# DLRM tower: reassigning PSUM banks across the three MLP layers and moving the row numbers of the one-hot compare into PSUM

A Trainium2 kernel in raw Bass, reviewed for correctness before it was run.

## The reference

~~~python
import numpy as np
import jax
import jax.numpy as jnp
def _softmax(x, axis=-1):
    return jax.nn.softmax(x, axis=axis)
def _gelu(x):
    return jax.nn.gelu(x, approximate=True)
def _silu(x):
    return jax.nn.silu(x)
def _sigmoid(x):
    return jax.nn.sigmoid(x)
def _layernorm(x, axis=-1, eps=1e-05):
    m = jnp.mean(x, axis=axis, keepdims=True)
    v = jnp.var(x, axis=axis, keepdims=True)
    return (x - m) / jnp.sqrt(v + eps)
def _scatter_add(tgt, idx, src, axis=0):
    return tgt.at[idx].add(src)
def _segment_sum(src, seg, n):
    return jax.ops.segment_sum(src, seg, n)
kernel_name = 'mk_dlrm_tower_d1_rec_r8_e22437'
def setup_inputs(seed: int=0):
    np.random.seed(seed)
    _w = jnp.asarray
    def _rec_inputs():
        import jax
        import jax.numpy as jnp
        _tk = jax.random.key(seed)
        ids = jnp.stack([jax.random.randint(jax.random.fold_in(_tk, 200 + f), (2048,), 0, v, jnp.int32) for f, v in enumerate([12500, 12500, 1250, 125000, 12500, 12500, 1250, 12500, 1000, 1000, 1000, 1000, 12500, 1250, 12500, 1000, 1000, 1000, 1000, 1000, 12500, 12500, 1250, 1000, 1000, 1000])], axis=1)
        tbl_0 = 0.05 * jax.random.normal(jax.random.fold_in(_tk, 500 + 0), (12500, 128), jnp.float32)
        tbl_1 = 0.05 * jax.random.normal(jax.random.fold_in(_tk, 500 + 1), (12500, 128), jnp.float32)
        tbl_2 = 0.05 * jax.random.normal(jax.random.fold_in(_tk, 500 + 2), (1250, 128), jnp.float32)
        tbl_3 = 0.05 * jax.random.normal(jax.random.fold_in(_tk, 500 + 3), (125000, 128), jnp.float32)
        tbl_4 = 0.05 * jax.random.normal(jax.random.fold_in(_tk, 500 + 4), (12500, 128), jnp.float32)
        tbl_5 = 0.05 * jax.random.normal(jax.random.fold_in(_tk, 500 + 5), (12500, 128), jnp.float32)
        tbl_6 = 0.05 * jax.random.normal(jax.random.fold_in(_tk, 500 + 6), (1250, 128), jnp.float32)
        tbl_7 = 0.05 * jax.random.normal(jax.random.fold_in(_tk, 500 + 7), (12500, 128), jnp.float32)
        tbl_8 = 0.05 * jax.random.normal(jax.random.fold_in(_tk, 500 + 8), (1000, 128), jnp.float32)
        tbl_9 = 0.05 * jax.random.normal(jax.random.fold_in(_tk, 500 + 9), (1000, 128), jnp.float32)
        tbl_10 = 0.05 * jax.random.normal(jax.random.fold_in(_tk, 500 + 10), (1000, 128), jnp.float32)
        tbl_11 = 0.05 * jax.random.normal(jax.random.fold_in(_tk, 500 + 11), (1000, 128), jnp.float32)
        tbl_12 = 0.05 * jax.random.normal(jax.random.fold_in(_tk, 500 + 12), (12500, 128), jnp.float32)
        tbl_13 = 0.05 * jax.random.normal(jax.random.fold_in(_tk, 500 + 13), (1250, 128), jnp.float32)
        tbl_14 = 0.05 * jax.random.normal(jax.random.fold_in(_tk, 500 + 14), (12500, 128), jnp.float32)
        tbl_15 = 0.05 * jax.random.normal(jax.random.fold_in(_tk, 500 + 15), (1000, 128), jnp.float32)
        tbl_16 = 0.05 * jax.random.normal(jax.random.fold_in(_tk, 500 + 16), (1000, 128), jnp.float32)
        tbl_17 = 0.05 * jax.random.normal(jax.random.fold_in(_tk, 500 + 17), (1000, 128), jnp.float32)
        tbl_18 = 0.05 * jax.random.normal(jax.random.fold_in(_tk, 500 + 18), (1000, 128), jnp.float32)
        tbl_19 = 0.05 * jax.random.normal(jax.random.fold_in(_tk, 500 + 19), (1000, 128), jnp.float32)
        tbl_20 = 0.05 * jax.random.normal(jax.random.fold_in(_tk, 500 + 20), (12500, 128), jnp.float32)
        tbl_21 = 0.05 * jax.random.normal(jax.random.fold_in(_tk, 500 + 21), (12500, 128), jnp.float32)
        tbl_22 = 0.05 * jax.random.normal(jax.random.fold_in(_tk, 500 + 22), (1250, 128), jnp.float32)
        tbl_23 = 0.05 * jax.random.normal(jax.random.fold_in(_tk, 500 + 23), (1000, 128), jnp.float32)
        tbl_24 = 0.05 * jax.random.normal(jax.random.fold_in(_tk, 500 + 24), (1000, 128), jnp.float32)
        tbl_25 = 0.05 * jax.random.normal(jax.random.fold_in(_tk, 500 + 25), (1000, 128), jnp.float32)
        _rk = jax.random.fold_in(_tk, 7)
        r_dense_features = -0.000520686 + 1.00062 * jax.random.normal(jax.random.fold_in(_rk, 101), (2048, 128), jnp.float32)
        W_top1 = 0.0405887 * jax.random.normal(jax.random.fold_in(_tk, 801), (607, 512), jnp.float32)
        W_top2 = 0.0441942 * jax.random.normal(jax.random.fold_in(_tk, 802), (512, 256), jnp.float32)
        W_top3 = 0.0625 * jax.random.normal(jax.random.fold_in(_tk, 803), (256, 1), jnp.float32)
        b_top1 = jnp.zeros((512,), jnp.float32)
        b_top2 = jnp.zeros((256,), jnp.float32)
        return (r_dense_features, ids, tbl_0, tbl_1, tbl_2, tbl_3, tbl_4, tbl_5, tbl_6, tbl_7, tbl_8, tbl_9, tbl_10, tbl_11, tbl_12, tbl_13, tbl_14, tbl_15, tbl_16, tbl_17, tbl_18, tbl_19, tbl_20, tbl_21, tbl_22, tbl_23, tbl_24, tbl_25, W_top1, b_top1, W_top2, b_top2, W_top3)
    r_dense_features, ids, tbl_0, tbl_1, tbl_2, tbl_3, tbl_4, tbl_5, tbl_6, tbl_7, tbl_8, tbl_9, tbl_10, tbl_11, tbl_12, tbl_13, tbl_14, tbl_15, tbl_16, tbl_17, tbl_18, tbl_19, tbl_20, tbl_21, tbl_22, tbl_23, tbl_24, tbl_25, W_top1, b_top1, W_top2, b_top2, W_top3 = _rec_inputs()
    def _L0_rec_setup():
        import jax, jax.numpy as jnp
        import numpy as np
        F = 26
        N = F + 1
        _TRIU_I, _TRIU_J = np.triu_indices(N, k=1)
        key = jax.random.key(seed)
        k1, k2 = jax.random.split(key)
        B, D = (2048, 128)
        dense_features = jax.random.normal(k1, (B, D), dtype=jnp.float32)
        sparse_features = jax.random.normal(k2, (B, F, D), dtype=jnp.float32)
        return {'dense_features': dense_features, 'sparse_features': sparse_features}
    _L0_rec_all = _L0_rec_setup()
    _L0_rec_in = {k: v for k, v in _L0_rec_all.items() if k in ()}
    del _L0_rec_all
    return {'r_dense_features': r_dense_features, 'ids': ids, 'tbl_0': tbl_0, 'tbl_1': tbl_1, 'tbl_2': tbl_2, 'tbl_3': tbl_3, 'tbl_4': tbl_4, 'tbl_5': tbl_5, 'tbl_6': tbl_6, 'tbl_7': tbl_7, 'tbl_8': tbl_8, 'tbl_9': tbl_9, 'tbl_10': tbl_10, 'tbl_11': tbl_11, 'tbl_12': tbl_12, 'tbl_13': tbl_13, 'tbl_14': tbl_14, 'tbl_15': tbl_15, 'tbl_16': tbl_16, 'tbl_17': tbl_17, 'tbl_18': tbl_18, 'tbl_19': tbl_19, 'tbl_20': tbl_20, 'tbl_21': tbl_21, 'tbl_22': tbl_22, 'tbl_23': tbl_23, 'tbl_24': tbl_24, 'tbl_25': tbl_25, 'W_top1': W_top1, 'b_top1': b_top1, 'W_top2': W_top2, 'b_top2': b_top2, 'W_top3': W_top3}
def reference(r_dense_features, ids, tbl_0, tbl_1, tbl_2, tbl_3, tbl_4, tbl_5, tbl_6, tbl_7, tbl_8, tbl_9, tbl_10, tbl_11, tbl_12, tbl_13, tbl_14, tbl_15, tbl_16, tbl_17, tbl_18, tbl_19, tbl_20, tbl_21, tbl_22, tbl_23, tbl_24, tbl_25, W_top1, b_top1, W_top2, b_top2, W_top3):
    import jax
    import jax.numpy as jnp
    def _L0_rec_ref(dense_features, sparse_features):
        import jax, jax.numpy as jnp
        import numpy as np
        F = 26
        N = F + 1
        _TRIU_I, _TRIU_J = np.triu_indices(N, k=1)
        combined = jnp.concatenate([dense_features[:, None, :], sparse_features], axis=1)
        interactions = jnp.einsum('bnd,bmd->bnm', combined, combined)
        interactions_flat = interactions[:, _TRIU_I, _TRIU_J]
        return jnp.concatenate([dense_features, interactions_flat], axis=1)
    e = jnp.stack([tbl_0[ids[:, 0]], tbl_1[ids[:, 1]], tbl_2[ids[:, 2]], tbl_3[ids[:, 3]], tbl_4[ids[:, 4]], tbl_5[ids[:, 5]], tbl_6[ids[:, 6]], tbl_7[ids[:, 7]], tbl_8[ids[:, 8]], tbl_9[ids[:, 9]], tbl_10[ids[:, 10]], tbl_11[ids[:, 11]], tbl_12[ids[:, 12]], tbl_13[ids[:, 13]], tbl_14[ids[:, 14]], tbl_15[ids[:, 15]], tbl_16[ids[:, 16]], tbl_17[ids[:, 17]], tbl_18[ids[:, 18]], tbl_19[ids[:, 19]], tbl_20[ids[:, 20]], tbl_21[ids[:, 21]], tbl_22[ids[:, 22]], tbl_23[ids[:, 23]], tbl_24[ids[:, 24]], tbl_25[ids[:, 25]]], axis=1)
    z = _L0_rec_ref(r_dense_features, e)
    z = z.reshape(z.shape[0], -1)
    h = jnp.concatenate([z, r_dense_features], axis=1)
    h = jnp.maximum(h @ W_top1 + b_top1, 0.0)
    h = jnp.maximum(h @ W_top2 + b_top2, 0.0)
    y = h @ W_top3
    return y
_drawn_inputs = setup_inputs
def setup_inputs(seed=0):
    import zlib
    import numpy as np
    out = dict(_drawn_inputs(seed))
    spreads = {'b_top1': (0.0, 0.1), 'b_top2': (0.0, 0.1)}
    factors = {}
    for name, (base, spread) in spreads.items():
        noise = np.random.default_rng([zlib.crc32(name.encode()), seed]).standard_normal(out[name].shape)
        drawn = base * np.exp(spread * noise) if base else spread * noise
        out[name] = jnp.asarray(drawn.astype(out[name].dtype))
    for name, factor in factors.items():
        out[name] = (out[name] * factor).astype(out[name].dtype)
    return out
~~~

## The kernel before

This version passed the check below.

~~~python
import numpy as np
import concourse.bass as bass
from concourse import mybir
from contextlib import ExitStack
P = 128
D = 128
TABLES = 26
FEATURES = TABLES + 1
SLOT = 28
LOOKED = [8, 9, 10, 11, 15, 16, 17, 18]
GATHERED = [k for k in range(TABLES) if k not in LOOKED]
LOOKS = len(LOOKED)
HALF = LOOKS // 2
EARLY = 2
STAGED = LOOKS - 2
PARTS = 8
GROUP_OF = 4
GROUPS = -(-len(GATHERED) // GROUP_OF)
STEPS = 2
AT_LAYER = [1, 2, 3]
IN_QUADRANT = P // STEPS // 4
SHIFTS = (FEATURES - 1) // 2
WRAPS = FEATURES - SHIFTS
CHUNK_I = 9
CHUNKS = FEATURES // CHUNK_I
CHUNK_ROWS = CHUNK_I * SHIFTS
BANK = 512
H1 = 512
H2 = 256
L1 = H1 // P
L2 = H2 // P
def tables_of(group):
    return GATHERED[group * GROUP_OF:(group + 1) * GROUP_OF]
def runs_of(some_tables):
    runs = []
    for n, k in enumerate(some_tables):
        if runs and runs[-1][1] + runs[-1][2] == k:
            runs[-1][2] += 1
        else:
            runs.append([n, k, 1])
    return runs
def looks_after(m, u, group):
    looks = [(m + 1, r) for r in range(HALF)] if u else [(m, r) for r in range(HALF, LOOKS)]
    if isinstance(m, int) and m + u == 0:
        looks = [(0, r) for r in range(EARLY, LOOKS)]
        return [look for n, look in enumerate(looks) if n * GROUPS // len(looks) == group]
    return [look for n, look in enumerate(looks) if n * (GROUPS - 1) // len(looks) == group]
def build(nc, dense_t, index_rows, look_ids_rows, tables, w1_dense, w1_pairs, b1, w2, b2, w3, y):
    fp32, fp32r, int32 = mybir.dt.float32, mybir.dt.float32r, mybir.dt.int32
    ALU = mybir.AluOpType
    ACT = mybir.ActivationFunctionType
    batch = dense_t.shape[1]
    tiles = batch // P
    assert batch % (2 * P) == 0 and tiles >= 6
    look_rows = tables[LOOKED[0]].shape[0] // PARTS
    assert all(tables[k].shape[0] == look_rows * PARTS for k in LOOKED)
    assert look_rows <= P and look_rows * PARTS <= 4096 and 2 <= LOOKS <= 8 and LOOKS % 2 == 0
    assert FEATURES < 32 and batch <= FEATURES * P
    ctx = ExitStack()
    with ctx:
        def sbuf(name, shape, dt=fp32):
            return ctx.enter_context(nc.sbuf_tensor(name, shape, dt))
        def psum(name, shape):
            return ctx.enter_context(nc.psum_tensor(name, shape, fp32))
        def sem(name):
            return ctx.enter_context(nc.semaphore(name))
        rows = [sbuf(f"rows{u}", [P, len(GATHERED), D]) for u in range(2)]
        index = sbuf("index", [P, tiles, TABLES], int32)
        turned = sbuf("turned", [D, 2, P, SLOT])
        grams = [sbuf(f"grams{u}", [P, FEATURES, P]) for u in range(2)]
        pairs = [sbuf(f"pairs{u}", [P, CHUNKS, P]) for u in range(2)]
        hidden1 = sbuf("hidden1", [P, L1, P])
        hidden2 = sbuf("hidden2", [P, L2, P])
        y_row = grams[0][32:33].rearrange("p a b -> p (a b)")[:, 0:batch]
        dense_sb = sbuf("dense_sb", [D, batch])
        identity = sbuf("identity", [P, P])
        look_ids = sbuf("look_ids", [P, LOOKS, 2 * P], int32)
        row_number = sbuf("row_number", [P, PARTS], int32)
        table_high = sbuf("table_high", [P, LOOKS, PARTS, D], fp32r)
        table_low = sbuf("table_low", [P, LOOKS, PARTS, D], fp32r)
        looked_sb = sbuf("looked_sb", [D, STAGED, 2 * P])
        match = [sbuf(f"match{b}", [P, PARTS, 2 * P], fp32r) for b in range(2)]
        w1_dense_two = sbuf("w1_dense_two", [D, 2, H1])
        w1_dense_sum = w1_dense_two[:, 0, :]
        w1_pairs_sb = sbuf("w1_pairs_sb", [CHUNK_ROWS, CHUNKS, H1])
        w2_sb = sbuf("w2_sb", [P, L1, H2])
        w3_sb = sbuf("w3_sb", [P, L2])
        b1_sb = sbuf("b1_sb", [P, L1])
        b2_sb = sbuf("b2_sb", [P, L2])
        scratch = [nc.dram_tensor(f"scratch{u}", (FEATURES, FEATURES + SHIFTS, P), fp32).ap() for u in range(2)]
        def raw_table(n):
            place = turned[0:look_rows, 1] if n < 2 else grams[(n - 2) // 3][0:look_rows]
            at = (n if n < 2 else (n - 2) % 3) * PARTS * D
            return place.rearrange("p a b -> p (a b)")[:, at:at + PARTS * D]
        turn_ps = [psum(f"turn_ps{b}", [P, BANK]) for b in range(2)]
        gram_ps = [psum(f"gram_ps{b}", [P, BANK]) for b in range(2)]
        layer1_ps = [psum(f"layer1_ps{h}", [P, L1 // 2, P]) for h in range(2)]
        layer23_ps = psum("layer23_ps", [P, BANK // P, P])
        layer2_ps = layer23_ps[:, 0:L2, :]
        layer3_ps = layer23_ps[0:1, L2, :]
        look_ps = psum("look_ps", [P, BANK])
        index_in = sem("index_in")
        look_ids_in = [sem(f"look_ids_in{h}") for h in range(2)]
        raw_table_in = [sem(f"raw_table_in{n}") for n in range(LOOKS)]
        dense_in = sem("dense_in")
        weights_in = sem("weights_in")
        gathered = [[sem(f"gathered{u}_{g}") for g in range(GROUPS)] for u in range(2)]
        tiles_opened = sem("tiles_opened")
        zeroed = sem("zeroed")
        identity_made = sem("identity_made")
        row_numbers_made = sem("row_numbers_made")
        tables_high = sem("tables_high")
        tables_split = sem("tables_split")
        weights_summed = sem("weights_summed")
        turn_done = [sem(f"turn_done{u}") for u in range(2)]
        turned_dve = sem("turned_dve")
        turned_act = sem("turned_act")
        match_ready = sem("match_ready")
        look_done = sem("look_done")
        looked = sem("looked")
        unpacked = sem("unpacked")
        gram_done = sem("gram_done")
        grams_dve = sem("grams_dve")
        grams_act = sem("grams_act")
        scratch_in = [sem(f"scratch_in{u}") for u in range(2)]
        wraps_in = [sem(f"wraps_in{u}") for u in range(2)]
        pairs_in = [sem(f"pairs_in{u}") for u in range(2)]
        layer1_done = sem("layer1_done")
        hidden1_ready = sem("hidden1_ready")
        layer2_done = sem("layer2_done")
        hidden2_ready = sem("hidden2_ready")
        layer3_done = sem("layer3_done")
        y_copied = sem("y_copied")
        y_stored = sem("y_stored")
        READS = CHUNKS * 16
        def after(eng, sem, count):
            if not isinstance(count, int) or count > 0:
                eng.wait_ge(sem, count)
        def bank_of(u, group):
            return (GROUPS * u + group) % 2
        def groups_in_bank(bank, m, u, group):
            return GROUPS * m + (GROUPS * u + group + 1 - bank) // 2
        def next_look(m, r):
            return (m, r + 1) if r + 1 < LOOKS else (m + 1, 0)
        def has_next(m, r):
            return not (isinstance(m, int) and (m, r) == (tiles // 2 - 1, LOOKS - 1))
        block = ctx.enter_context(nc.Block())
        @block.sync
        def _(sp):
            def known(value):
                return value if isinstance(value, int) else sp.snap(sp.to_reg(value))
            def load_look_ids(m, h):
                row, matched = (known(v) for v in (2 * m + h, LOOKS * (m - 1) + HALF * (h + 1)))
                after(sp, match_ready, matched)
                sp.dma_start(look_ids[:, HALF * h:HALF * (h + 1), :].rearrange("p n s -> p (n s)"),
                             look_ids_rows[bass.ds(row, 1)].broadcast_to([P, HALF * 2 * P])).then_inc(
                                 look_ids_in[h], 16)
            def repack(m, u):
                t = 2 * m + u
                copied, reads, written, layer1s = (
                    known(v) for v in (STEPS * (t + 1), READS * m, 16 * (m + 1), 2 * (t - 1)))
                sp.wait_ge(grams_dve, copied)
                sp.wait_ge(grams_act, copied)
                after(sp, pairs_in[u], reads)
                sp.dma_start(scratch[u][:, 0:FEATURES, :], grams[u][0:FEATURES]).then_inc(scratch_in[u], 16)
                sp.dma_start(scratch[u][WRAPS:, FEATURES:, :],
                             grams[u][WRAPS:FEATURES, 0:SHIFTS, :]).then_inc(wraps_in[u], 16)
                after(sp, layer1_done, layer1s)
                width = FEATURES + SHIFTS
                for c in range(CHUNKS):
                    if c == 0:
                        sp.wait_ge(scratch_in[u], written)
                    if (c + 1) * CHUNK_I > WRAPS >= c * CHUNK_I:
                        sp.wait_ge(wraps_in[u], written)
                    first = c * CHUNK_I * (width + 1) + 1
                    skewed = bass.AP(scratch[u].tensor, first * P, [[(width + 1) * P, CHUNK_I], [P, SHIFTS], [1, P]])
                    sp.dma_start(pairs[u][0:CHUNK_ROWS, c, :], skewed).then_inc(pairs_in[u], 16)
            sp.dma_start(index[:].rearrange("p t k -> p (t k)"), index_rows).then_inc(index_in, 16)
            load_look_ids(0, 0)
            load_look_ids(0, 1)
            for n, k in enumerate(LOOKED):
                sp.dma_start(raw_table(n), tables[k].rearrange("(p c) d -> p (c d)", c=PARTS)).then_inc(
                    raw_table_in[n], 16)
            sp.wait_ge(raw_table_in[LOOKS - 1], 16)
            sp.dma_start(dense_sb[:], dense_t).then_inc(dense_in, 16)
            sp.dma_start(w1_dense_two[:], w1_dense).then_inc(weights_in, 16)
            sp.dma_start(w1_pairs_sb[:], w1_pairs).then_inc(weights_in, 16)
            sp.dma_start(b1_sb[:], b1).then_inc(weights_in, 16)
            sp.dma_start(w2_sb[:], w2).then_inc(weights_in, 16)
            sp.dma_start(b2_sb[:], b2).then_inc(weights_in, 16)
            sp.dma_start(w3_sb[:], w3).then_inc(weights_in, 16)
            load_look_ids(1, 0)
            def step(m, u, more_ids=True):
                if more_ids:
                    load_look_ids(m + u, 1 - u)
                repack(m - 1, u)
            last_m = tiles // 2 - 1
            step(1, 0)
            step(1, 1)
            with sp.Fori(2, last_m) as m:
                step(m, 0)
                step(m, 1)
            step(last_m, 0)
            step(last_m, 1, more_ids=False)
            for u in range(2):
                repack(last_m, u)
            sp.wait_ge(y_copied, tiles + 1)
            sp.dma_start(y, y_row).then_inc(y_stored, 16)
            sp.wait_ge(y_stored, 16)
        @block.gpsimd
        def _(pool):
            def gather_tile(m, u):
                after(pool, turn_done[u], GROUPS * m)
                pool.sem_inc(tiles_opened, 1)
                for group in range(GROUPS):
                    for n, k in enumerate(tables_of(group)):
                        pool.indirect_dma_start(
                            out=rows[u][:, group * GROUP_OF + n, :], out_offset=None, in_=tables[k],
                            in_offset=bass.IndirectOffsetOnAxis(ap=index[:, 2 * m + u, k:k + 1], axis=0),
                        ).then_inc(gathered[u][group], 16)
            nc.gpsimd.memset(identity[:], 0.0).then_inc(zeroed, 1)
            pool.wait_ge(zeroed, 1)
            nc.gpsimd.affine_select(out=identity[:], in_=identity[:], compare_op=ALU.not_equal, fill=1.0,
                                    base=0, pattern=[[-1, P]], channel_multiplier=1).then_inc(identity_made, 1)
            nc.gpsimd.iota(row_number[:], pattern=[[1, PARTS]], base=0,
                           channel_multiplier=PARTS).then_inc(row_numbers_made, 1)
            pool.wait_ge(index_in, 16)
            for m in range(tiles // 2):
                gather_tile(m, 0)
                gather_tile(m, 1)
        @block.tensor
        def _(pe):
            def turn(m, u, group):
                bank = bank_of(u, group)
                after(pe, (turned_dve, turned_act)[bank], groups_in_bank(bank, m, u, group))
                ks = tables_of(group)
                pe.wait_ge(gathered[u][group], 16 * len(ks) * (m + 1))
                for n in range(len(ks)):
                    last = nc.tensor.transpose(turn_ps[bank][:, n * P:(n + 1) * P],
                                               rows[u][:, group * GROUP_OF + n, :], identity[:])
                last.then_inc(turn_done[u], 1)
            def look(m, r):
                if isinstance(m, int) and m == 0:
                    pe.wait_ge(tables_split, r + 1)
                pe.wait_ge(match_ready, LOOKS * m + r + 1)
                after(pe, looked, LOOKS * m + r)
                for c in range(PARTS):
                    for part in (table_high, table_low):
                        last = nc.tensor.matmul(look_ps[:, 0:2 * P], part[0:look_rows, r, c, :],
                                                match[r % 2][0:look_rows, c, :],
                                                start=(c == 0 and part is table_high),
                                                stop=(c == PARTS - 1 and part is table_low))
                last.then_inc(look_done, 1)
            def gram(m, u, step):
                t = 2 * m + u
                if step == 0:
                    pe.wait_ge(turned_dve, groups_in_bank(0, m, u, GROUPS))
                    pe.wait_ge(turned_act, groups_in_bank(1, m, u, GROUPS))
                    pe.wait_ge(unpacked, m + 1)
                    pe.wait_ge(looked, LOOKS * (m + 1))
                after(pe, grams_dve, STEPS * t + step - 1)
                after(pe, grams_act, STEPS * t + step - 1)
                for x in range(IN_QUADRANT):
                    for s in range(4):
                        of_sample = turned[:, u, (step * 4 + s) * IN_QUADRANT + x, 0:FEATURES]
                        last = nc.tensor.matmul(
                            gram_ps[step][s * 32:s * 32 + FEATURES, x * FEATURES:(x + 1) * FEATURES],
                            of_sample, of_sample, start=True, stop=True)
                last.then_inc(gram_done, 1)
            def layer1(m, u):
                pe.wait_ge(pairs_in[u], READS * (m + 1))
                for o in range(L1):
                    nc.tensor.matmul(layer1_ps[o // 2][:, o % 2, :], w1_dense_sum[:, o * P:(o + 1) * P],
                                     dense_sb[:, bass.ts(2 * m + u, P)], start=True, stop=False)
                    for c in range(CHUNKS):
                        last = nc.tensor.matmul(layer1_ps[o // 2][:, o % 2, :], w1_pairs_sb[:, c, o * P:(o + 1) * P],
                                                pairs[u][0:CHUNK_ROWS, c, :],
                                                start=False, stop=(c == CHUNKS - 1))
                    if o % 2 == 1:
                        last.then_inc(layer1_done, 1)
            def layer2(m, u):
                t = 2 * m + u
                pe.wait_ge(hidden1_ready, t + 1)
                pe.wait_ge(y_copied, t + 1)
                for o in range(L2):
                    for c in range(L1):
                        last = nc.tensor.matmul(layer2_ps[:, o, :], w2_sb[:, c, o * P:(o + 1) * P],
                                                hidden1[:, c, :], start=(c == 0), stop=(c == L1 - 1))
                last.then_inc(layer2_done, 1)
            def layer3(m, u):
                pe.wait_ge(hidden2_ready, 2 * m + u + 1)
                for c in range(L2):
                    last = nc.tensor.matmul(layer3_ps, w3_sb[:, c:c + 1], hidden2[:, c, :],
                                            start=(c == 0), stop=(c == L2 - 1))
                last.then_inc(layer3_done, 1)
            def tile(m, u, grams=True, layers=True, looks=True, last=False):
                gm = m - 1 + u
                for group in range(GROUPS):
                    turn(m, u, group)
                    if looks:
                        for look_of in looks_after(m, u, group):
                            look(*look_of)
                    if grams and group < STEPS:
                        gram(gm, 1 - u, group)
                    if layers and group == AT_LAYER[0]:
                        layer1(m - 1, u)
                    if layers and group == AT_LAYER[1] and not last:
                        layer2(m - 1, u)
                    if layers and group == AT_LAYER[2] and not last:
                        layer3(m - 1, u)
            pe.wait_ge(identity_made, 1)
            for r in range(EARLY):
                look(0, r)
            tile(0, 0, grams=False, layers=False)
            tile(0, 1, layers=False)
            pe.wait_ge(weights_summed, 1)
            pe.wait_ge(dense_in, 16)
            last_m = tiles // 2 - 1
            with pe.Fori(1, last_m) as m:
                tile(m, 0)
                tile(m, 1)
            tile(last_m, 0)
            tile(last_m, 1, looks=False, last=True)
            layer2(last_m - 1, 1)
            for step in range(STEPS):
                gram(last_m, 1, step)
            layer1(last_m, 0)
            layer3(last_m - 1, 1)
            layer2(last_m, 0)
            layer1(last_m, 1)
            layer3(last_m, 0)
            layer2(last_m, 1)
            layer3(last_m, 1)
        def take_turned(eng, copy, done, m, u, group):
            eng.wait_ge(turn_done[u], GROUPS * m + group + 1)
            bank = turn_ps[bank_of(u, group)]
            for n, k, length in runs_of(tables_of(group)):
                last = copy(turned[:, u, :, 1 + k:1 + k + length],
                            bank[:, n * P:(n + length) * P].rearrange("d (f s) -> d s f", f=length))
            last.then_inc(done, 1)
        def take_gram(eng, copy, done, quadrants, m, u, step):
            eng.wait_ge(gram_done, STEPS * (2 * m + u) + step + 1)
            if step == 0:
                after(eng, scratch_in[u], 16 * m)
                after(eng, wraps_in[u], 16 * m)
            for s in quadrants:
                sample = (step * 4 + s) * IN_QUADRANT
                last = copy(grams[u][0:FEATURES, :, sample:sample + IN_QUADRANT],
                            gram_ps[step][s * 32:s * 32 + FEATURES, 0:IN_QUADRANT * FEATURES].rearrange(
                                "i (x j) -> i j x", j=FEATURES))
            last.then_inc(done, 1)
        @block.vector
        def _(dve):
            def matches(m, r):
                if r % HALF == 0:
                    dve.wait_ge(look_ids_in[r // HALF], 16 * (m + 1))
                after(dve, look_done, LOOKS * m + r - 1)
                shape = [look_rows, PARTS, 2 * P]
                nc.vector.tensor_tensor(
                    match[r % 2][0:look_rows], look_ids[0:look_rows, r].unsqueeze(1).broadcast_to(shape),
                    row_number[0:look_rows].unsqueeze(2).broadcast_to(shape),
                    ALU.is_equal).then_inc(match_ready, 1)
            def split_low(n):
                dve.wait_ge(tables_high, n + 1)
                nc.vector.tensor_tensor(table_low[0:look_rows, n].rearrange("p c d -> p (c d)"), raw_table(n),
                                        table_high[0:look_rows, n].bitcast(fp32).rearrange("p c d -> p (c d)"),
                                        ALU.subtract).then_inc(tables_split, 1)
            def relu2(m, u):
                dve.wait_ge(layer2_done, 2 * m + u + 1)
                for o in range(L2):
                    last = nc.vector.tensor_scalar(hidden2[:, o, :], layer2_ps[:, o, :], b2_sb[:, o:o + 1], 0.0,
                                                   ALU.add, ALU.max)
                last.then_inc(hidden2_ready, 1)
            def copy_y(m, u):
                t = 2 * m + u
                dve.wait_ge(layer3_done, t + 1)
                nc.vector.tensor_copy(y_row[:, bass.ts(t, P)], layer3_ps).then_inc(y_copied, 1)
            def take_steps(m, u, step):
                take_gram(dve, nc.vector.tensor_copy, grams_dve, (0, 1), m, u, step)
            def tile(m, u, grams=True, layers=True, looks=True, last=False):
                gm = m - 1 + u
                for group in range(GROUPS):
                    if bank_of(u, group) == 0:
                        take_turned(dve, nc.vector.tensor_copy, turned_dve, m, u, group)
                    if looks:
                        for look_of in looks_after(m, u, group):
                            if has_next(*look_of):
                                matches(*next_look(*look_of))
                    if grams and group < STEPS:
                        take_steps(gm, 1 - u, group)
                    if layers and group == AT_LAYER[1] and not last:
                        relu2(m - 1, u)
                    if layers and group == AT_LAYER[2] and not last:
                        copy_y(m - 1, u)
            dve.sem_inc(y_copied, 1)
            dve.wait_ge(row_numbers_made, 1)
            matches(0, 0)
            for n in range(LOOKS):
                split_low(n)
                if n in (2, 5):
                    matches(0, (n + 1) // 3)
            tile(0, 0, grams=False, layers=False)
            dve.wait_ge(weights_in, 6 * 16)
            nc.vector.tensor_tensor(w1_dense_sum, w1_dense_two[:, 0, :], w1_dense_two[:, 1, :],
                                    ALU.add).then_inc(weights_summed, 1)
            tile(0, 1, layers=False)
            last_m = tiles // 2 - 1
            with dve.Fori(1, last_m) as m:
                tile(m, 0)
                tile(m, 1)
            tile(last_m, 0)
            tile(last_m, 1, looks=False, last=True)
            for step in range(STEPS):
                take_steps(last_m, 1, step)
                if step == 0:
                    relu2(last_m - 1, 1)
            copy_y(last_m - 1, 1)
            for u in range(2):
                relu2(last_m, u)
                copy_y(last_m, u)
        @block.scalar
        def _(act):
            def relu1(m, u):
                for o in range(L1):
                    if o % 2 == 0:
                        act.wait_ge(layer1_done, 2 * (2 * m + u) + o // 2 + 1)
                    last = nc.scalar.activation(hidden1[:, o, :], layer1_ps[o // 2][:, o % 2, :], ACT.Relu,
                                                bias=b1_sb[:, o:o + 1])
                last.then_inc(hidden1_ready, 1)
            def split_high(n):
                act.wait_ge(raw_table_in[n], 16)
                nc.scalar.copy(table_high[0:look_rows, n].rearrange("p c d -> p (c d)"),
                               raw_table(n)).then_inc(tables_high, 1)
            def take_look(m, r):
                if r == 0:
                    after(act, unpacked, m)
                act.wait_ge(look_done, LOOKS * m + r + 1)
                if r < STAGED:
                    nc.scalar.copy(looked_sb[:, r, :], look_ps[:, 0:2 * P]).then_inc(looked, 1)
                else:
                    nc.scalar.copy(turned[:, :, :, 1 + LOOKED[r]],
                                   look_ps[:, 0:2 * P].rearrange("d (u s) -> d u s", u=2)).then_inc(looked, 1)
            def unpack(m):
                act.wait_ge(looked, LOOKS * m + STAGED)
                for n in range(STAGED):
                    nc.scalar.copy(turned[:, :, :, 1 + LOOKED[n]],
                                   looked_sb[:, n, :].rearrange("d (u s) -> d u s", u=2))
                nc.scalar.copy(turned[:, :, :, 0],
                               dense_sb[:, bass.ts(m, 2 * P)].rearrange("d (u s) -> d u s", u=2)).then_inc(
                                   unpacked, 1)
            def take_steps(m, u, step):
                take_gram(act, nc.scalar.copy, grams_act, (2, 3), m, u, step)
            def tile(m, u, grams=True, layers=True, looks=True, last=False):
                gm = m - 1 + u
                for group in range(GROUPS):
                    if bank_of(u, group) == 1:
                        take_turned(act, nc.scalar.copy, turned_act, m, u, group)
                    if looks:
                        for look_of in looks_after(m, u, group):
                            take_look(*look_of)
                    if grams and group < STEPS:
                        take_steps(gm, 1 - u, group)
                    if layers and group == AT_LAYER[0]:
                        relu1(m - 1, u)
                    if u == 0 and group == (STEPS - 1 if grams else GROUPS - 3):
                        unpack(m)
            for n in range(LOOKS):
                split_high(n)
            for r in range(EARLY):
                take_look(0, r)
            act.wait_ge(dense_in, 16)
            act.wait_ge(tables_split, 2)
            tile(0, 0, grams=False, layers=False)
            tile(0, 1, layers=False)
            act.wait_ge(weights_in, 6 * 16)
            last_m = tiles // 2 - 1
            with act.Fori(1, last_m) as m:
                tile(m, 0)
                tile(m, 1)
            tile(last_m, 0)
            tile(last_m, 1, looks=False, last=True)
            for step in range(STEPS):
                take_steps(last_m, 1, step)
            for u in range(2):
                relu1(last_m, u)
def kernel(**inputs):
    import concourse.bacc as bacc
    from concourse.bass_utils import run_bass_kernel_spmd
    a = {name: np.ascontiguousarray(value) for name, value in inputs.items()}
    w1, w2, w3 = a["W_top1"], a["W_top2"], a["W_top3"]
    batch = a["ids"].shape[0]
    n_pairs = FEATURES * (FEATURES - 1) // 2
    w1_dense = np.stack([w1[:D], w1[D + n_pairs:]], axis=1)
    row_of = {}
    for i in range(FEATURES):
        for j in range(i + 1, FEATURES):
            row_of[i, j] = D + len(row_of)
    order = [row_of[min(i, (i + s) % FEATURES), max(i, (i + s) % FEATURES)]
             for i in range(FEATURES) for s in range(1, SHIFTS + 1)]
    w1_pairs = w1[order].reshape(CHUNKS, CHUNK_ROWS, H1).transpose(1, 0, 2)
    look_ids_rows = a["ids"][:, LOOKED].reshape(batch // (2 * P), 2 * P, 2, HALF).transpose(0, 2, 3, 1)
    look_ids_rows = look_ids_rows.reshape(-1, HALF * 2 * P)
    index_rows = a["ids"].reshape(batch // P, P, TABLES).transpose(1, 0, 2).reshape(P, -1)
    arrays = {
        "dense_t": a["r_dense_features"].T, "index_rows": index_rows, "look_ids_rows": look_ids_rows,
        **{f"table{k}": a[f"tbl_{k}"] for k in range(TABLES)},
        "w1_dense": w1_dense, "w1_pairs": w1_pairs, "b1": a["b_top1"].reshape(L1, P).T,
        "w2": w2.reshape(L1, P, H2).transpose(1, 0, 2), "b2": a["b_top2"].reshape(L2, P).T,
        "w3": w3.reshape(L2, P).T,
    }
    arrays = {name: np.ascontiguousarray(v) for name, v in arrays.items()}
    nc = bacc.Bacc("TRN2", target_bir_lowering=False, num_devices=1)
    ap = {name: nc.dram_tensor(f"in_{name}", v.shape, mybir.dt.from_np(v.dtype), kind="ExternalInput").ap()
          for name, v in arrays.items()}
    y = nc.dram_tensor("out_y", (1, batch), mybir.dt.float32, kind="ExternalOutput").ap()
    build(nc, ap["dense_t"], ap["index_rows"], ap["look_ids_rows"], [ap[f"table{k}"] for k in range(TABLES)],
          ap["w1_dense"], ap["w1_pairs"], ap["b1"], ap["w2"], ap["b2"], ap["w3"], y)
    result = run_bass_kernel_spmd(nc, [{f"in_{name}": v for name, v in arrays.items()}], core_ids=[0])
    return result.results[0]["out_y"].reshape(batch, 1)
~~~

## The change

The change keeps the row numbers for the one-hot compare in PSUM, so that the large VectorE `is_equal` reads only one operand from SBUF and takes less of the SBUF port it shares with GpSimd, which is generating gather descriptors. To free a bank, layer 2 accumulates in the first layer-1 bank and layer 3 in the second, once the ReLU of layer 1 has emptied them. The wait on `y_copied` moves from `layer2` to `layer1`, and the tail runs the last two tiles' layers in sequence.

~~~diff
--- before.py
+++ after.py
@@ -94,11 +94,11 @@
             return place.rearrange("p a b -> p (a b)")[:, at:at + PARTS * D]
         turn_ps = [psum(f"turn_ps{b}", [P, BANK]) for b in range(2)]
         gram_ps = [psum(f"gram_ps{b}", [P, BANK]) for b in range(2)]
         layer1_ps = [psum(f"layer1_ps{h}", [P, L1 // 2, P]) for h in range(2)]
-        layer23_ps = psum("layer23_ps", [P, BANK // P, P])
-        layer2_ps = layer23_ps[:, 0:L2, :]
-        layer3_ps = layer23_ps[0:1, L2, :]
+        layer2_ps = layer1_ps[0]
+        layer3_ps = layer1_ps[1][0:1, 0, :]
+        row_number_ps = psum("row_number_ps", [P, PARTS])
         look_ps = psum("look_ps", [P, BANK])
         index_in = sem("index_in")
         look_ids_in = [sem(f"look_ids_in{h}") for h in range(2)]
         raw_table_in = [sem(f"raw_table_in{n}") for n in range(LOOKS)]
@@ -108,8 +108,9 @@
         tiles_opened = sem("tiles_opened")
         zeroed = sem("zeroed")
         identity_made = sem("identity_made")
         row_numbers_made = sem("row_numbers_made")
+        row_numbers_copied = sem("row_numbers_copied")
         tables_high = sem("tables_high")
         tables_split = sem("tables_split")
         weights_summed = sem("weights_summed")
         turn_done = [sem(f"turn_done{u}") for u in range(2)]
@@ -268,8 +269,9 @@
                             of_sample, of_sample, start=True, stop=True)
                 last.then_inc(gram_done, 1)
             def layer1(m, u):
                 pe.wait_ge(pairs_in[u], READS * (m + 1))
+                pe.wait_ge(y_copied, 2 * m + u + 1)
                 for o in range(L1):
                     nc.tensor.matmul(layer1_ps[o // 2][:, o % 2, :], w1_dense_sum[:, o * P:(o + 1) * P],
                                      dense_sb[:, bass.ts(2 * m + u, P)], start=True, stop=False)
                     for c in range(CHUNKS):
@@ -280,9 +282,8 @@
                         last.then_inc(layer1_done, 1)
             def layer2(m, u):
                 t = 2 * m + u
                 pe.wait_ge(hidden1_ready, t + 1)
-                pe.wait_ge(y_copied, t + 1)
                 for o in range(L2):
                     for c in range(L1):
                         last = nc.tensor.matmul(layer2_ps[:, o, :], w2_sb[:, c, o * P:(o + 1) * P],
                                                 hidden1[:, c, :], start=(c == 0), stop=(c == L1 - 1))
@@ -323,15 +324,13 @@
             tile(last_m, 1, looks=False, last=True)
             layer2(last_m - 1, 1)
             for step in range(STEPS):
                 gram(last_m, 1, step)
-            layer1(last_m, 0)
             layer3(last_m - 1, 1)
-            layer2(last_m, 0)
-            layer1(last_m, 1)
-            layer3(last_m, 0)
-            layer2(last_m, 1)
-            layer3(last_m, 1)
+            for u in range(2):
+                layer1(last_m, u)
+                layer2(last_m, u)
+                layer3(last_m, u)
         def take_turned(eng, copy, done, m, u, group):
             eng.wait_ge(turn_done[u], GROUPS * m + group + 1)
             bank = turn_ps[bank_of(u, group)]
             for n, k, length in runs_of(tables_of(group)):
@@ -357,9 +356,9 @@
                 after(dve, look_done, LOOKS * m + r - 1)
                 shape = [look_rows, PARTS, 2 * P]
                 nc.vector.tensor_tensor(
                     match[r % 2][0:look_rows], look_ids[0:look_rows, r].unsqueeze(1).broadcast_to(shape),
-                    row_number[0:look_rows].unsqueeze(2).broadcast_to(shape),
+                    row_number_ps[0:look_rows].unsqueeze(2).broadcast_to(shape),
                     ALU.is_equal).then_inc(match_ready, 1)
             def split_low(n):
                 dve.wait_ge(tables_high, n + 1)
                 nc.vector.tensor_tensor(table_low[0:look_rows, n].rearrange("p c d -> p (c d)"), raw_table(n),
@@ -393,8 +392,10 @@
                     if layers and group == AT_LAYER[2] and not last:
                         copy_y(m - 1, u)
             dve.sem_inc(y_copied, 1)
             dve.wait_ge(row_numbers_made, 1)
+            nc.vector.tensor_copy(row_number_ps[:], row_number[:]).then_inc(row_numbers_copied, 1)
+            dve.wait_ge(row_numbers_copied, 1)
             matches(0, 0)
             for n in range(LOOKS):
                 split_low(n)
                 if n in (2, 5):
~~~

## The check

The check is the build for the chip, then a run in the instruction-level simulator with its race detector on. The run must end, and the outputs must be finite and agree with the reference within bounds. The ways it can end:

A. it passes
B. a data race: two accesses to the same memory (SBUF, PSUM or DRAM) that nothing orders, a PSUM bank conflict among them
C. a semaphore race: a wait that different increments can meet, or an increment or clear that is not ordered with a wait and can change what the wait sees
D. deadlock or hang: instructions wait on each other for ever, whether the build finds the cycle, the simulator stops, or the run times out
E. NaN or inf turns up in an output or on the way
F. wrong values: finite, but they differ from the reference by more than the check allows
G. a read of memory that was never written or still holds another tile's data, or an access out of bounds
H. the build refuses the kernel: no space, an operand or instruction that the hardware rules do not allow, or a check of the builder such as low-precision accumulation
I. the chip stops the program with an error

## The review, before the run

**Reuse of the layer banks (most at risk).** For tile t, `layer1` writes both `layer1_ps` tensors. ScalarE reads them in `relu1` and raises `hidden1_ready` on its last activation.
- `layer2(t)` overwrites `layer1_ps[0]` after `pe.wait_ge(hidden1_ready, t + 1)`, so both banks have been read by then.
- `relu2(t)` reads that bank after `layer2_done`.
- `layer3(t)` writes row 0 of `layer1_ps[1]` after `hidden2_ready`. ScalarE's reads of that bank were already ordered by the wait in `layer2(t)`.
- `copy_y(t)` reads it after `layer3_done`.
- `layer1(t+1)` must follow both VectorE reads. `y_copied` starts at 1 through `dve.sem_inc(y_copied, 1)` and is t+2 after `copy_y(t)`. The new wait for tile t+1 asks for `2 * m + u + 1`, which is t+2. It is exact, and tile 0 asks for 1.
- ScalarE's `relu1(t+1)` against VectorE's reads for tile t is ordered through `y_copied`, PE and `layer1_done`, so no pair of engines meets in a bank.

**Deadlock.** The only new edge between engines is `layer1(t+1)` on `copy_y(t)`.
- In the steady loop PE issues layers 1, 2 and 3 of tile t at groups 1, 2 and 3. `layer1(t+1)` comes at group 1 of the next pass.
- VectorE reaches `copy_y(t)` at group 3 of the earlier pass. Apart from its waits on SP's DMAs, everything ahead of it there needs only PE work of that pass or earlier.
- SP's `repack(t)` waits for `layer1_done` of tiles through t-2. That now reaches back to `copy_y(t-3)`, which is older than anything SP holds up.

**Tail.** The old order put `layer1(last_m, 0)` before `layer3(last_m - 1, 1)`, which would now wait on itself. The new order is `layer2(last_m-1,1)`, two grams, `layer3(last_m-1,1)`, then layers 1, 2, 3 for each u.
- VectorE runs take_steps 0, `relu2`, take_steps 1, `copy_y`, then `relu2`/`copy_y` per u. ScalarE runs two take_steps and two `relu1`. Both agree with PE.
- `layer1(last_m,0)` needs `y_copied` of 2·last_m+1, given by `copy_y(last_m-1,1)`. The next needs one more, given by `copy_y(last_m,0)`.
- SP's last two repacks need only layer 1 of tiles through 2·last_m-1, already issued. The final wait for `tiles + 1` is met.

**hidden1 and hidden2.** `layer2(t)` still precedes `layer1(t+1)` on PE, and `layer3(t)` precedes `layer2(t+1)`. The next ReLU writes are therefore safe.

**Accumulation bits.** The Trainium skill's PSUM page says a starting matmul clears the bits of its whole bank in the quadrants it writes. Groups in a shared bank run one after another, each with `start=True` on its first matmul. No open partial sum is lost.

**PSUM space.** Two `turn_ps`, two `gram_ps`, two `layer1_ps`, `row_number_ps` and `look_ps` make eight banks if each tensor gets its own.
- `row_number_ps` is only 32 bytes per partition. If it were packed beside `look_ps`, VectorE reads would collide with PE writes.
- The earlier version let ScalarE read the half-bank `layer1_ps[0]` while PE wrote `layer1_ps[1]` and passed, so short tensors appear to be padded to a bank.

**Row numbers.** `row_numbers_made` guards the Pool iota. `dve.wait_ge(row_numbers_copied, 1)` guards VectorE's own read after write. All 128 × 8 values are written, and only VectorE touches that bank.
- The copy turns int32 into fp32, a 4-byte PSUM write.
- The compare has one PSUM and one SBUF input, within the one-PSUM-input limit of the same page. It mixes int32 with fp32.
- Row numbers reach 1023 and ids 999, both exact in fp32.

**Operands.** `layer2_ps` is [128, 2, 128] and `layer3_ps` is [1, 128], the shapes used before. No use of `layer23_ps` remains.

The least trusted place is the new compare: its mixed dtypes and the placement of its small PSUM tensor.

A 88%, B 4%, C 1%, D 2%, E 0.5%, F 1.5%, G 0.5%, H 2%, I 0.5%.

Forecast: A

## The result

The version passed the check. It also gave the right result on a Trainium2 chip.

## An earlier try

An earlier version of this change failed with a data race:

~~~text
PsumBankConflict: PSUM bank conflict (core 0): DVE READ(look_ps) and the earlier PE WRITE(look_ps) both use PSUM bank 7, partitions 0-31, and nothing orders them: the earlier instruction is PE instruction #16 and engine DVE is only synchronized with PE instructions through #0. Two engines may not access one 2048-byte PSUM bank within the same 32-partition quadrant at the same time, reads included and whether or not their bytes overlap (here partitions 0-127 on PE and 0-124 on DVE): the bank is one single-ported RAM per partition and the hardware does not arbitrate. On trn2 the NEFF runs to completion and NRT reports TRAINIUM_NC_ERROR_TYPE_PSUM_COLLISION (NRT_EXEC_COMPLETED_WITH_ERR, code 1004), a colliding read can return corrupted data and a colliding Activation or DVE write is mostly dropped; measured for every pairing of a PE write, an Activation read or write and a DVE read or write in one block, clean across quadrants and across banks. Order the two with a semaphore wait, or put them on different banks. (neuron-cc's scheduler fences such pairs, in a pass concourse does not run; Tile serializes the accesses to each PSUM bank.)
[cut]
~~~

From that version to this one:

~~~diff
--- before.py
+++ after.py
@@ -95,11 +95,10 @@
         turn_ps = [psum(f"turn_ps{b}", [P, BANK]) for b in range(2)]
         gram_ps = [psum(f"gram_ps{b}", [P, BANK]) for b in range(2)]
         layer1_ps = [psum(f"layer1_ps{h}", [P, L1 // 2, P]) for h in range(2)]
-        layer23_ps = psum("layer23_ps", [P, BANK // P, P])
-        layer2_ps = layer23_ps[:, 0:L2, :]
-        layer3_ps = layer23_ps[0:1, L2, :]
+        layer2_ps = layer1_ps[0]
+        layer3_ps = layer1_ps[1][0:1, 0, :]
+        row_number_ps = psum("row_number_ps", [P, PARTS])
         look_ps = psum("look_ps", [P, BANK])
-        row_number_ps = look_ps[:, BANK - PARTS:BANK]
         index_in = sem("index_in")
         look_ids_in = [sem(f"look_ids_in{h}") for h in range(2)]
         raw_table_in = [sem(f"raw_table_in{n}") for n in range(LOOKS)]
@@ -271,6 +270,7 @@
                 last.then_inc(gram_done, 1)
             def layer1(m, u):
                 pe.wait_ge(pairs_in[u], READS * (m + 1))
+                pe.wait_ge(y_copied, 2 * m + u + 1)
                 for o in range(L1):
                     nc.tensor.matmul(layer1_ps[o // 2][:, o % 2, :], w1_dense_sum[:, o * P:(o + 1) * P],
                                      dense_sb[:, bass.ts(2 * m + u, P)], start=True, stop=False)
@@ -283,7 +283,6 @@
             def layer2(m, u):
                 t = 2 * m + u
                 pe.wait_ge(hidden1_ready, t + 1)
-                pe.wait_ge(y_copied, t + 1)
                 for o in range(L2):
                     for c in range(L1):
                         last = nc.tensor.matmul(layer2_ps[:, o, :], w2_sb[:, c, o * P:(o + 1) * P],
@@ -326,13 +325,11 @@
             layer2(last_m - 1, 1)
             for step in range(STEPS):
                 gram(last_m, 1, step)
-            layer1(last_m, 0)
             layer3(last_m - 1, 1)
-            layer2(last_m, 0)
-            layer1(last_m, 1)
-            layer3(last_m, 0)
-            layer2(last_m, 1)
-            layer3(last_m, 1)
+            for u in range(2):
+                layer1(last_m, u)
+                layer2(last_m, u)
+                layer3(last_m, u)
         def take_turned(eng, copy, done, m, u, group):
             eng.wait_ge(turn_done[u], GROUPS * m + group + 1)
             bank = turn_ps[bank_of(u, group)]
@@ -396,7 +393,7 @@
                         copy_y(m - 1, u)
             dve.sem_inc(y_copied, 1)
             dve.wait_ge(row_numbers_made, 1)
-            nc.vector.tensor_copy(row_number_ps, row_number[:]).then_inc(row_numbers_copied, 1)
+            nc.vector.tensor_copy(row_number_ps[:], row_number[:]).then_inc(row_numbers_copied, 1)
             dve.wait_ge(row_numbers_copied, 1)
             matches(0, 0)
             for n in range(LOOKS):
~~~

## Which parts matter

Each of these was run through the same check:

- the change without its part at lines 361 to 397 (from `row_number[0:look_rows].unsqueeze(2).broadcast_to(shape),`) of the kernel before: passed the check

## Why

**Row numbers in PSUM.** `matches(m, r)` runs one look ahead of PE. Its wait is `after(dve, look_done, LOOKS * m + r - 1)`, so it asks only that look r-2 is done, while look r-1 may be writing `look_ps`. For `matches(0, 1)` the count is 0 and `after` emits no wait at all.

A read of anything in the bank of `look_ps` from any of these compares after `matches(0, 0)` is therefore unordered against PE. The earlier try did that with `row_number_ps = look_ps[:, BANK - PARTS:BANK]`. The detector reported DVE READ(look_ps) against PE WRITE(look_ps) in bank 7, although the row numbers sat in columns that `look` never writes.

The passing version declares `row_number_ps = psum("row_number_ps", [P, PARTS])`, and no other engine's code names that tensor. `look_ps` was the eighth PSUM tensor declared in the earlier try, and the report puts it in bank 7. This fits one bank per tensor, the half-bank `layer1_ps` pair included. Had the new tensor shared the bank of `look_ps`, the same unordered pair would have been there to report.

Within VectorE, `dve.wait_ge(row_numbers_copied, 1)` orders the copy before the first compare. Row numbers end at 1023 and ids at 999, exact in fp32.

**Layer banks.** The new bank was paid for by putting layers 2 and 3 into the layer-1 banks.
- `layer2(t)` overwrites `layer1_ps[0]` after `pe.wait_ge(hidden1_ready, t + 1)`. That increment is on the last activation of `relu1`, so both banks have been read.
- `layer3(t)` writes after `hidden2_ready`, so VectorE has read layer 2's result.
- `layer1(t+1)` waits for `y_copied` to reach t+2. With the seed `dve.sem_inc(y_copied, 1)`, that is exactly the value after `copy_y(t)`.

In the loop, other waits also seem to order `copy_y(t)` before `layer1(t+1)`, if VectorE finishes in order. After a u=0 tile, `turn` for group 1 waits for VectorE's group-4 copy, which follows `copy_y`. After a u=1 tile, the look in group 1 waits for a match that VectorE issues after `copy_y`.

In the tail nothing else does. PE goes from `layer3(last_m - 1, 1)` straight to `layer1(last_m, 0)`. Without the moved wait, its writes to `layer1_ps[1]` would be unordered with `copy_y(last_m - 1, 1)` (not run).

**Tail order.** The old tail issued `layer1(last_m, 0)` and then `layer3(last_m - 1, 1)`. With the moved wait, that first call would need `y_copied` at 2·last_m + 1. Only `copy_y(last_m - 1, 1)` gives this value, and it needs the later `layer3`. PE would have waited on its own later instruction (not run). The loop `for u in range(2):` with layers 1, 2, 3 in turn removes this.

**What the runs settle.** The earlier try shows that sharing the bank of `look_ps` fails. The run without the copy and the changed compare passed, so the bank reassignment stands on its own. No run shown had the shared layer banks without the `layer1` wait or with the old tail (the kernel before and the earlier try had separate banks), so those two accounts rest on the code. Nothing shown measures whether the PSUM operand makes the kernel faster.

## On a chip

The version also gave the right result on a Trainium2 chip, so for that run nothing about correctness is left open. A simulator pass alone leaves open whether a missed overlap corrupts data: by the Trainium skill's page "PSUM — Partial Sum Buffer", the chip does not arbitrate bank collisions, and colliding reads may return wrong data. Chip timing is not shown.

## The review in hindsight

The forecast was right. The deciding step was following `y_copied` from its seed of 1: "It is exact, and tile 0 asks for 1", together with seeing that the old tail "would now wait on itself" and that the new order agrees across PE, VectorE and ScalarE.

It also named the hazard that sank the earlier try: packed beside `look_ps`, "VectorE reads would collide with PE writes". It closed this by an inference about padding from the half-bank `layer1_ps` tensors, and the report's bank 7 for the eighth tensor agrees.

One gap is real but harmless. It did not give the count that makes such a collision certain to be unordered, namely `LOOKS * m + r - 1` in `matches`, which is 0 for the second match and so emits no wait.

The deadlock argument for the loop, "needs only PE work of that pass or earlier", was stated rather than counted out. The run ended, so the conclusion held.

## What to carry to other kernels

Before placing a constant in spare columns of a PSUM bank, list which engines touch that bank while the constant is read: disjoint columns do not help, as the earlier try's report shows. When two stages come to share a bank, move the guard to the first writer of the next round and count its semaphore from the seed value. Then walk the epilogue separately, since an order that was legal with separate banks can make an engine wait for its own later instruction.
